# A change to a kernel

A Trainium2 kernel in Tile. Each change is traced through the code before it is run; then its result is given, and at the end why.

## The inputs

From the reference program:

~~~python
kernel_name = 'mk_adj_resnorm_d2_adj_1024_38a92d'
def setup_inputs(seed: int = 0):
    np.random.seed(seed)
    _w = jnp.asarray
    def _rec_inputs():
        import jax
        import jax.numpy as jnp
        _gk = jax.random.key(seed)
        x = -0.0003929 + 0.9999 * jax.random.normal(jax.random.fold_in(_gk, 1), (32, 512, 1024), jnp.float32)
        _w = (1.0 + jnp.arange(512, dtype=jnp.float32)) ** -0.5
        _w = _w / _w.mean()
        _pij = jnp.clip(0.0625 * _w[:, None] * _w[None, :], 0.0, 1.0)
        _a = jax.random.uniform(jax.random.fold_in(_gk, 2), (512, 512)) < _pij
        _a = jnp.logical_or(_a, jnp.swapaxes(_a, -1, -2))
        _a = jnp.logical_or(_a, jnp.eye(512, dtype=bool))
        _af = _a.astype(jnp.float32)
        _af = _af * jax.random.uniform(jax.random.fold_in(_gk, 3), (512, 512), jnp.float32, 0.05, 0.198159)
        adj = _af
        return x, adj
    x, adj = _rec_inputs()
    def _L0_gnn_setup():
        import jax, jax.numpy as jnp
        import numpy as np
        NEG_SLOPE = 0.01
        key = jax.random.key(seed)
        k1, k2, k3, k4, k5 = jax.random.split(key, 5)
        B, C, N, O = (32, 512, 1024, 512)
        x = jax.random.normal(k1, (B, C, N), dtype=jnp.float32)
        wq = jax.random.normal(k2, (C,), dtype=jnp.float32) * (1.0 / np.sqrt(C))
        wk = jax.random.normal(k3, (C,), dtype=jnp.float32) * (1.0 / np.sqrt(C))
        wm = jax.random.normal(k4, (O, C), dtype=jnp.float32) * (1.0 / np.sqrt(C))
        bm = jax.random.normal(k5, (O,), dtype=jnp.float32) * 0.01
        return {'x': x, 'wq': wq, 'wk': wk, 'wm': wm, 'bm': bm}
    _L0_gnn_all = _L0_gnn_setup()
    _L0_gnn_in = {k: v for k, v in _L0_gnn_all.items() if k in ('wq', 'wk', 'bm', )}
    del _L0_gnn_all
    def _L1_gnn_setup():
        import jax, jax.numpy as jnp
        import numpy as np
        DIM = 199
        K_HOP = 3
        def _khop_support(n, k):
            A = np.eye(n, dtype=np.float64)
            idx = np.arange(n)
            A[idx, (idx + 1) % n] = 1.0
            A[(idx + 1) % n, idx] = 1.0
            S = np.linalg.matrix_power(A, k)
            return (S > 0).astype(np.float32)
        key = jax.random.key(seed)
        kx, kk = jax.random.split(key)
        batch, n, f = (256, DIM, 1024)
        x = jax.random.normal(kx, (batch, n, f), dtype=jnp.float32)
        support = jnp.asarray(_khop_support(n, K_HOP))
        limit = float(np.sqrt(6.0 / (n + n)))
        kernel = jax.random.uniform(kk, (n, n), minval=-limit, maxval=limit, dtype=jnp.float32)
        bias = jnp.zeros((f,), dtype=jnp.float32)
        return {'x': x, 'support': support, 'kernel': kernel, 'bias': bias}
    _L1_gnn_all = _L1_gnn_setup()
    _L1_gnn_in = {k: v for k, v in _L1_gnn_all.items() if k in ('bias', )}
    del _L1_gnn_all
    return {
        "x": x,
        "adj": adj,
        "L0_gnn_wq": _L0_gnn_in["wq"],
        "L0_gnn_wk": _L0_gnn_in["wk"],
        "L0_gnn_bm": _L0_gnn_in["bm"],
        "L1_gnn_bias": _L1_gnn_in["bias"],
    }
~~~

## The kernel

This version passes the check below.

~~~python
from contextlib import ExitStack
import concourse.bass as bass
import concourse.tile as tile
from concourse import mybir
from concourse.masks import make_identity
from concourse._compat import with_exitstack
F32 = mybir.dt.float32
BF16 = mybir.dt.bfloat16
I8 = mybir.dt.int8
U32 = mybir.dt.uint32
AF = mybir.ActivationFunctionType
ALU = mybir.AluOpType
AX = mybir.AxisListType
NEG_SLOPE = 0.01
EPS = 1e-5
TINY = 2.0**-126
FAR = -1e30
@with_exitstack
def gat_gcn_resnorm_kernel(
    ctx: ExitStack,
    tc: tile.TileContext,
    x: bass.AP,
    adj: bass.AP,
    wq: bass.AP,
    wk: bass.AP,
    bm: bass.AP,
    bias: bass.AP,
    out: bass.AP,
):
    nc = tc.nc
    P = 128
    B, C, N = x.shape
    CT = C // P
    NT = N // P
    H = 512
    NH = N // H
    CE = C // 2 + 1
    ZW = C + 2
    G = P // 2
    RH = 60
    R = 2 * RH
    NB = N // R + 1
    LAST = N - (NB - 1) * R
    TL = 48
    NS = 2 * ((NB - 1) * RH + TL)
    const = ctx.enter_context(tc.tile_pool(name="const", bufs=1))
    xpool = ctx.enter_context(tc.tile_pool(name="xpool", bufs=12))
    tpool = ctx.enter_context(tc.tile_pool(name="tpool", bufs=2))
    ypool = ctx.enter_context(tc.tile_pool(name="ypool", bufs=4))
    vpool = ctx.enter_context(tc.tile_pool(name="vpool", bufs=4))
    junk = ctx.enter_context(tc.tile_pool(name="junk", bufs=1))
    small = ctx.enter_context(tc.tile_pool(name="small", bufs=3))
    ps_mm = ctx.enter_context(tc.tile_pool(name="ps_mm", bufs=3, space=bass.MemoryType.PSUM))
    ps_t = ctx.enter_context(tc.tile_pool(name="ps_t", bufs=1, space=bass.MemoryType.PSUM))
    dram = ctx.enter_context(tc.tile_pool(name="dram", bufs=1, space=bass.MemoryType.DRAM))
    ident = const.tile([P, P], F32, name="ident")
    make_identity(nc, ident)
    mhalf = const.tile([P, 1], F32, name="mhalf")
    nc.vector.memset(mhalf, -0.5)
    adj_sb = const.tile([P, CT, C], F32, name="adj_sb")
    nc.sync.dma_start(out=adj_sb, in_=adj.rearrange("(r p) c -> p r c", p=P))
    wq_sb = const.tile([P, CT], F32, name="wq_sb")
    nc.scalar.dma_start(out=wq_sb, in_=wq.rearrange("(t p) -> p t", p=P))
    wk_sb = const.tile([P, CT], F32, name="wk_sb")
    nc.scalar.dma_start(out=wk_sb, in_=wk.rearrange("(t p) -> p t", p=P))
    bm_sb = const.tile([P, CT], F32, name="bm_sb")
    nc.scalar.dma_start(out=bm_sb, in_=bm.rearrange("(t p) -> p t", p=P))
    bias_bc = const.tile([P, N], F32, name="bias_bc")
    nc.scalar.dma_start(out=bias_bc, in_=bias.partition_broadcast(P))
    tri = const.tile([P, 2, G], F32, name="tri")
    nc.vector.memset(tri, 1.0)
    for half in range(2):
        p0 = half * G
        nc.gpsimd.affine_select(
            out=tri[p0 : p0 + G, 0, :], in_=tri[p0 : p0 + G, 0, :], pattern=[[-2, G]],
            compare_op=ALU.is_ge, fill=0.0, base=half * RH, channel_multiplier=1,
        )
        nc.gpsimd.affine_select(
            out=tri[p0 : p0 + G, 1, :], in_=tri[p0 : p0 + G, 1, :], pattern=[[2, G]],
            compare_op=ALU.is_ge, fill=0.0, base=-2 - half * RH, channel_multiplier=-1,
        )
    nc.vector.memset(tri[:, :, 0:1], 1.0)
    for row, i in ((0, 0), (G, 1)):
        nc.vector.memset(tri[row : row + 1, i, :], 1.0)
        nc.vector.memset(tri[row : row + 1, 1 - i, :], 0.0)
    el = const.tile([P, 2], F32, name="el")
    nc.vector.memset(el[:, 0:1], 1.0)
    nc.vector.memset(el[:, 1:2], NEG_SLOPE)
    nc.vector.memset(el[0:1, :], 0.0)
    nc.vector.memset(el[G : G + 1, :], 0.0)
    nel = const.tile([P, 2], F32, name="nel")
    nc.vector.tensor_scalar(nel, el, -1.0, None, ALU.mult)
    first = const.tile([P, 2 * N - P], BF16, name="first")
    nc.vector.memset(first, TINY)
    nc.gpsimd.affine_select(
        out=first, in_=first, pattern=[[-1, 2 * N - P]], compare_op=ALU.is_ge,
        fill=0.0, base=N - P - 1, channel_multiplier=1,
    )
    zrow = const.tile([P, NT, ZW], F32, name="zrow")
    zs = const.tile([P, NB, ZW], F32, name="zs")
    nc.vector.memset(zs, 0.0)
    nc.vector.memset(zs[:, :, 0:1], FAR)
    nc.vector.memset(zs[:, :, C + 1 : ZW], 1.0)
    for row in (0, G):
        nc.vector.memset(zs[row : row + 1, :, C + 1 : ZW], 0.0)
    xs = {}
    def load(b, ct):
        xt = xpool.tile([P, N], F32, name=f"x_{b}_{ct}", tag="x")
        nc.sync.dma_start(out=xt, in_=x[b, ct * P : (ct + 1) * P, :])
        xs.setdefault(b, []).append(xt)
    for b in range(3):
        for ct in range(CT):
            load(b, ct)
    tdb = [dram.tile([3 * NS, ZW], F32, name=f"td{i}", tag=f"td{i}") for i in range(2)]
    for td in tdb:
        nc.sync.dma_start(
            out=td.rearrange("(s u) c -> s u c", u=3)[N:NS, 0, :], in_=zs[P + N - NS : P, 0, :]
        )
        odd = td.rearrange("(s w u) c -> s w (u c)", w=2, u=3)
        for r in range(0, NS // 2, P):
            n = min(P, NS // 2 - r)
            nc.sync.dma_start(
                out=odd[r : r + n, 1, ZW : 3 * ZW],
                in_=zs[0:n, 0:2, :].rearrange("p j c -> p (j c)"),
            )
    wmT = const.tile([P, CT, ZW], F32, name="wmT")
    for ct in range(CT):
        pt = ps_mm.tile([P, C], F32, name=f"pt_{ct}", tag="mm")
        for ot in range(CT):
            nc.tensor.transpose(
                pt[:, ot * P : (ot + 1) * P], adj_sb[:, ot, ct * P : (ct + 1) * P], ident
            )
        if ct % 2:
            nc.scalar.copy(wmT[:, ct, 1 : C + 1], pt)
        else:
            nc.vector.tensor_copy(wmT[:, ct, 1 : C + 1], pt)
    nc.vector.tensor_copy(wmT[:, :, 0], wq_sb)
    nc.vector.tensor_copy(wmT[:, :, C + 1], wk_sb)
    w1 = adj_sb
    nc.vector.tensor_tensor(w1, adj_sb, adj_sb, ALU.mult)
    for ct in range(CT):
        nc.vector.tensor_tensor(
            w1[:, ct, ct * P : (ct + 1) * P], w1[:, ct, ct * P : (ct + 1) * P], ident, ALU.add
        )
    lo, hi = slice(0, H), slice(H, N)
    nc.vector.tensor_tensor(bias_bc[:, hi], bias_bc[:, hi], bias_bc[:, lo], ALU.subtract)
    C2 = C // 2
    ws = const.tile([P, 3, CT // 2, C2], F32, name="ws")
    a11, a12 = w1[:, 0 : CT // 2, 0:C2], w1[:, CT // 2 : CT, 0:C2]
    a21, a22 = w1[:, 0 : CT // 2, C2:C], w1[:, CT // 2 : CT, C2:C]
    nc.vector.tensor_tensor(ws[:, 0], a21, a22, ALU.add)
    nc.vector.tensor_tensor(ws[:, 1], ws[:, 0], a11, ALU.subtract)
    nc.vector.tensor_tensor(ws[:, 2], a12, ws[:, 1], ALU.subtract)
    nc.vector.tensor_tensor(a21, a11, a21, ALU.subtract)
    quarters = {
        "A11": a11, "A12": a12, "A22": a22,
        "S1": ws[:, 0], "S2": ws[:, 1], "S3": a21, "S4": ws[:, 2],
    }
    lq = const.tile([P, 2 * NB * G], F32, name="lq")
    lw = lq.rearrange("p (k g) -> p k g", g=G)
    rows = const.tile([P, NT, 3 * ZW], F32, name="rows")
    room = {
        ("T1", 0): (5, 2), ("T2", 0): (5, 0), ("T2", 1): (5, 1),
        ("T1", 1): (6, 0), ("T3", 1): (6, 2), ("T3", 0): (6, 1),
        ("T4", 0): (7, 0), ("T4", 1): (7, 2),
    }
    info = {}
    ys = {}
    vs = {}
    ranks = {}
    due = {}
    us = {}
    ops = {}
    zps = {}
    tabs = {}
    tds = {}
    mixes = {}
    bws = {}
    qbs = {}
    tops = {}
    def project(b, nt, part):
        xb = xs[b]
        if part == 0:
            zps[b, nt] = ps_mm.tile([P, 2, H], F32, name=f"zp_{b}_{nt}", tag="mm")
        zp = zps[b, nt]
        for ct in range(part * CT // 2, (part + 1) * CT // 2):
            for h in range(2):
                nc.tensor.matmul(
                    zp[:, h, 0:CE],
                    xb[ct][:, nt * P : (nt + 1) * P],
                    wmT[:, ct, h * CE : (h + 1) * CE],
                    start=(ct == 0),
                    stop=(ct == CT - 1),
                )
        if part == 1:
            nc.scalar.copy(
                zrow[:, nt, :].rearrange("p (h c) -> p h c", h=2), zps.pop((b, nt))[:, :, 0:CE]
            )
    def peak(b):
        tops[b] = small.tile([P, 1], F32, name=f"q8_{b}", tag="q8")
        nc.vector.tensor_reduce(tops[b], zrow[:, :, 0], AX.X, ALU.max)
        kc = small.tile([P, NT], F32, name=f"kc_{b}", tag="kc")
        nc.vector.tensor_copy(kc, zrow[:, :, C + 1])
        nc.vector.memset(zrow[:, :, C + 1], 1.0)
        info[b] = kc
    def spread(b, to="lq"):
        pool, tag = (ps_mm, "mm") if to == "v" else (ps_t, "t")
        qb = pool.tile([P, N], F32, name=f"qb_{b}", tag=tag)
        for nt in range(NT):
            nc.tensor.transpose(
                qb[:, nt * P : (nt + 1) * P], zrow[:, nt, 0:1].to_broadcast([P, P]), ident
            )
        mx = ps_mm.tile([P, N], F32, name=f"mx_{b}", tag="mm")
        nc.tensor.transpose(mx[:, 0:P], tops.pop(b).to_broadcast([P, P]), ident)
        qmax = small.tile([P, 1], F32, name=f"qmax_{b}", tag="qmax")
        bw = small.tile([P, 2], F32, name=f"bw_{b}", tag="bw")
        nc.vector.tensor_reduce(qmax, mx[:, 0:P], AX.X, ALU.max)
        nc.vector.tensor_scalar(bw, nel, qmax, None, ALU.mult)
        if to == "v":
            qs = vpool.tile([P, N], F32, name=f"qs_{b}", tag="v")
            nc.scalar.copy(qs, qb)
            qb = qs
        else:
            qs = lq[:, 0:N]
            nc.scalar.copy(qs, qb)
        td = tdb[b % 2]
        rank = small.tile([P, NT], F32, name=f"rank_{b}", tag="rank")
        ranki = small.tile([P, NT], U32, name=f"ranki_{b}", tag="ranki")
        sgn = small.tile([P, NT], F32, name=f"sgn_{b}", tag="sgn")
        ranks[b] = (rank, ranki)
        tds[b] = td
        bws[b] = bw
        info[b] = (qs, info[b], sgn, qmax)
        qbs[b] = qb
    def place(b, nt):
        rank, ranki = ranks[b]
        qs = qbs[b]
        o = N - P - nt * P
        lt = junk.tile([P, N], I8, name=f"lt_{b}_{nt}", tag="lt")
        nc.vector.scalar_tensor_tensor(
            lt, qs, zrow[:, nt, 0:1], first[:, o : o + N],
            ALU.subtract, ALU.is_lt, accum_out=rank[:, nt : nt + 1],
        )
        nc.vector.tensor_scalar(ranki[:, nt : nt + 1], rank[:, nt : nt + 1], 3.0, None, ALU.mult)
    def send(b, nt):
        td, ranki = tds[b], ranks[b][1]
        sc = nc.gpsimd.indirect_dma_start(
            out=td[:, :],
            out_offset=bass.IndirectOffsetOnAxis(ap=ranki[:, nt : nt + 1], axis=0),
            in_=zrow[:, nt, :],
            in_offset=None,
            bounds_check=3 * N - 3,
            oob_is_err=False,
        )
        tc.declare_no_dep(sc.ins, group=f"sc_{b}", reason="ranks are distinct")
        tc.add_to_no_dep_group(f"sc_{b}", sc.ins)
    def order(b, nt):
        place(b, nt)
        send(b, nt)
    def count(b, nt):
        qs, kc, sgn, qmax = info[b]
        sg = junk.tile([P, N], I8, name=f"sg_{b}_{nt}", tag="sg")
        nc.scalar.activation(
            sg, qs, AF.Sign, bias=kc[:, nt : nt + 1], accum_out=sgn[:, nt : nt + 1]
        )
    def share(b):
        qs, kc, sgn, qmax = info[b]
        half = small.tile([P, NT], U32, name=f"half_{b}", tag="half")
        nc.vector.tensor_scalar(half, sgn, -0.25, 0.25 * N - 0.25, ALU.mult, ALU.add)
        idx = small.tile([P, NT], U32, name=f"idx_{b}", tag="idx")
        nc.vector.tensor_scalar(idx, half, 2.0, None, ALU.mult)
        t = small.tile([P, 2, NT], F32, name=f"tk_{b}", tag="tk")
        nc.vector.tensor_scalar(t[:, 0, :], kc, qmax, 0.0, ALU.add, ALU.min)
        nc.vector.tensor_scalar(t[:, 1, :], kc, qmax, 0.0, ALU.add, ALU.max)
        tl = small.tile([P, NT], F32, name=f"tl_{b}", tag="tl")
        nc.vector.scalar_tensor_tensor(tl, t[:, 0, :], NEG_SLOPE, t[:, 1, :], ALU.mult, ALU.add)
        ac = small.tile([P, NT, 3], F32, name=f"ac_{b}", tag="ac")
        nc.scalar.activation(ac[:, :, 1], t[:, 0, :], AF.Exp, scale=1.0 - NEG_SLOPE)
        nc.scalar.activation(ac[:, :, 2], t[:, 1, :], AF.Exp, scale=NEG_SLOPE - 1.0)
        info[b] = (idx, ac, kc, tl)
    def fetch(b):
        zd = tds[b].rearrange("(s u) c -> s u c", u=3)
        full = zd[0 : (NB - 1) * R, 0, :].rearrange("(j q p) c -> q p j c", q=2, p=RH)
        for half in range(2):
            r = (NB - 1) * R + half * RH
            n = min(RH, N - r)
            nc.sync.dma_start(
                out=zs[half * G + 1 : half * G + 1 + n, NB - 1, :], in_=zd[r : r + n, 0, :]
            )
        for j0, j1 in ((0, 2), (NB - 2, NB - 1), (2, NB - 2)):
            for half in range(2):
                nc.sync.dma_start(
                    out=zs[half * G + 1 : half * G + 1 + RH, j0:j1, :],
                    in_=full[half, :, j0:j1, :],
                )
    def weigh(b, part):
        bw = bws[b]
        if part == 0:
            w = small.tile([P, 2, NB], F32, name=f"w_{b}", tag="w")
            tabs[b] = w
        w = tabs[b]
        some = ((NB - 2, NB), (0, 2)) if part == 0 else ((0, NB - 2), (2, NB))
        for i, (j0, j1) in enumerate(some):
            nc.scalar.activation(
                w[:, i, j0:j1], zs[:, j0:j1, 0], AF.Exp,
                bias=bw[:, i : i + 1], scale=el[:, i : i + 1],
            )
        for i, (j0, j1) in enumerate(some):
            if part == 1:
                j0, j1 = max(j0, 1), min(j1, NB - 1)
            k = j0 - 1 if i == 0 else NB - 1 + j0
            nc.vector.tensor_tensor(
                lw[:, k : k + j1 - j0],
                tri[:, i, :].unsqueeze(1).to_broadcast([P, j1 - j0, G]),
                w[:, i, j0:j1].unsqueeze(2).to_broadcast([P, j1 - j0, G]),
                ALU.mult,
            )
        if part == 1:
            ends = w.rearrange("p i j -> p (i j)")[:, 0 : 2 * NB : 2 * NB - 1]
            nc.vector.tensor_tensor(
                lw[:, 2 * NB - 2 :], tri, ends.unsqueeze(2).to_broadcast([P, 2, G]), ALU.mult
            )
    def table(b, step, by=nc.gpsimd, pool=ps_t):
        td = tds[b].rearrange("(s w u) c -> s w u c", w=2, u=3)
        tp = pool.tile([P, 2, H], F32, name=f"tp_{b}_{step}", tag="t" if pool is ps_t else "mm")
        js = (NB - 1 - step, step)
        ks = (js[0] - 1 if js[0] else 2 * NB - 2, 2 * NB - 1 if js[1] == NB - 1 else NB - 1 + js[1])
        for h in range(2):
            for i, j in enumerate(js):
                nc.tensor.matmul(
                    tp[i * G : (i + 1) * G, h, 0:CE], lw[:, ks[i], :],
                    zs[:, j, h * CE : (h + 1) * CE], start=True, stop=True,
                )
        ts = tpool.tile([P, ZW], F32, name=f"ts_{b}_{step}", tag="ts")
        nc.scalar.copy(ts.rearrange("p (h c) -> p h c", h=2), tp[:, :, 0:CE])
        for i, j in enumerate(js):
            to = j - 1 + 2 * i
            if 0 <= to < NB and i == 0:
                by.tensor_copy(zs[0:1, to, 1:ZW], ts[0:1, 1:ZW])
            elif 0 <= to < NB:
                nc.scalar.copy(zs[G : G + 1, to, 1:ZW], ts[G : G + 1, 1:ZW])
        for i, j in enumerate(js):
            n = RH if j < NB - 1 else TL
            nc.sync.dma_start(
                out=td[j * RH : j * RH + n, 0, 1 + i, :], in_=ts[i * G + 1 : i * G + 1 + n, :]
            )
    def pick(b, mt):
        idx = info[b][0]
        nc.gpsimd.indirect_dma_start(
            out=rows[:, mt, :],
            out_offset=None,
            in_=tds[b].rearrange("(s u) c -> s (u c)", u=3),
            in_offset=bass.IndirectOffsetOnAxis(ap=idx[:, mt : mt + 1], axis=0),
            bounds_check=N,
            oob_is_err=False,
        )
    def own(b, k0=0, k1=NT):
        idx, ac, kc, tl = info[b]
        if k0 == 0:
            g = rows.rearrange("p k (u c) -> p k u c", u=3)
            ra = small.tile([P, NT, 3], F32, name=f"ra_{b}", tag="ra")
            mixes[b] = (g, ra)
        g, ra = mixes[b]
        n, ks = k1 - k0, slice(k0, k1)
        t = small.tile([P, NT], F32, name=f"s_{b}_{k0}", tag="s")[:, 0:n]
        nc.vector.tensor_tensor(t, g[:, ks, 0, 0], kc[:, ks], ALU.add)
        nc.vector.scalar_tensor_tensor(t, t, NEG_SLOPE, t, ALU.mult, ALU.max)
        nc.vector.tensor_tensor(t, t, tl[:, ks], ALU.subtract)
        nc.scalar.activation(ac[:, ks, 0], t, AF.Exp)
    def norm(b, k0=0, k1=NT):
        idx, ac, kc, tl = info[b]
        g, ra = mixes[b]
        n, ks = k1 - k0, slice(k0, k1)
        den = small.tile([P, NT], F32, name=f"den_{b}_{k0}", tag="den")[:, 0:n]
        nc.vector.tensor_tensor(ra[:, ks], g[:, ks, :, C + 1], ac[:, ks], ALU.mult)
        nc.vector.tensor_reduce(den, ra[:, ks], AX.X, ALU.add)
        nc.vector.reciprocal(den, den)
        nc.vector.tensor_tensor(
            ra[:, ks], ac[:, ks], den.unsqueeze(2).to_broadcast([P, n, 3]), ALU.mult
        )
    def shares(b, k0=0, k1=NT):
        own(b, k0, k1)
        norm(b, k0, k1)
    def scale(b, some):
        g, ra = mixes[b]
        for k in some:
            u = g[:, k, 1, 1 : C + 1]
            nc.scalar.activation(u, u, AF.Copy, scale=ra[:, k, 1:2])
    def gain(b, some):
        g, ra = mixes[b]
        for k in some:
            u = g[:, k, 1, 1 : C + 1]
            for i in (2, 0):
                nc.vector.scalar_tensor_tensor(
                    u, g[:, k, i, 1 : C + 1], ra[:, k, i : i + 1], u, ALU.mult, ALU.add
                )
            us.setdefault(b, []).append(u)
    def stats(key, t):
        who = "_".join(str(i) for i in key)
        st = small.tile([P, NH, 6], F32, name=f"st_{who}", tag="st")
        for h in range(NH):
            nc.vector.bn_stats(st[:, h, :], t[:, h * H : (h + 1) * H])
        mv = small.tile([P, 2], F32, name=f"mv_{who}", tag="mv")
        nc.vector.bn_aggr(mv, st)
        due[key] = [t, mv]
    def root(*key):
        mv = due[key][1]
        rs = small.tile([P, 1], F32, name="rs_" + "_".join(str(i) for i in key), tag="rs")
        nc.gpsimd.tensor_scalar(rs, mv[:, 1:2], EPS, None, ALU.add)
        nc.gpsimd.tensor_tensor(rs, rs, mhalf, ALU.pow)
        due[key].append(rs)
    def shift(*key):
        t, mv, rs = due[key]
        nb = small.tile([P, 1], F32, name="nb_" + "_".join(str(i) for i in key), tag="nb")
        nc.vector.scalar_tensor_tensor(nb, mv[:, 0:1], -1.0, rs, ALU.mult, ALU.mult)
        due[key].append(nb)
    def apply(*key, by=None):
        t, mv, rs, nb = due.pop(key)
        if by is None:
            nc.scalar.activation(t, t, AF.Identity, bias=nb, scale=rs)
        else:
            by.tensor_scalar(t, t, rs, nb, ALU.mult, ALU.add)
    def turn(b, ot):
        ub = us[b]
        op = ps_mm.tile([P, N], F32, name=f"op_{b}_{ot}", tag="mm")
        for mt in range(NT):
            nc.tensor.transpose(
                op[:, mt * P : (mt + 1) * P], ub[mt][:, ot * P : (ot + 1) * P], ident
            )
        t = ypool.tile([P, N], F32, name=f"y_{b}_{ot}", tag="y")
        nc.scalar.activation(t, op, AF.Relu, bias=bm_sb[:, ot : ot + 1])
        ys.setdefault(b, []).append(t)
    def join(b, ot):
        if ot > 0:
            shift(0, b, ot - 1)
        t = ys[b][ot]
        nc.vector.tensor_tensor(t, t, xs[b][ot], ALU.add)
        stats((0, b, ot), t)
        if ot > 0:
            apply(0, b, ot - 1)
    def sums(b, *some):
        yt = ys[b]
        for name, a in some:
            k, u = room[name, a]
            t = rows[:, k, u * ZW : u * ZW + H]
            t1, t2 = [rows[:, k, u * ZW : u * ZW + H] for k, u in (room["T1", a], room["T2", a])]
            y1, y2 = yt[a], yt[CT // 2 + a]
            of, less = {
                "T1": (y1[:, hi], y1[:, lo]), "T2": (y2[:, hi], t1),
                "T3": (y2[:, hi], y1[:, hi]), "T4": (y2[:, lo], t2),
            }[name]
            (nc.gpsimd if a and name != "T1" else nc.vector).tensor_tensor(t, of, less, ALU.subtract)
    def layer1(b):
        yt = ys[b]
        def part(name, a):
            if name[0] == "Y":
                return yt[(CT // 2) * (name[1] == "2") + a][:, lo if name[2] == "1" else hi]
            k, u = room[name, a]
            return rows[:, k, u * ZW : u * ZW + H]
        def make(w, y, m):
            if m == 0 or b == B - 1 and w in ("S4", "A12"):
                ops[b, w] = ps_mm.tile([P, 2, H], F32, name=f"o{w}_{b}_{m}", tag="mm")
            for a in range(CT // 2):
                nc.tensor.matmul(
                    ops[b, w][:, m, :], quarters[w][:, a, m * P : (m + 1) * P], part(y, a),
                    start=(a == 0), stop=(a == CT // 2 - 1),
                )
        def read(mt, half, w, m, *of):
            if (b, mt) not in vs:
                vs[b, mt] = vpool.tile([P, N], F32, name=f"v_{b}_{mt}", tag="v")
            x0 = ops[b, w][:, m, :] if w else vs[b, mt][:, half]
            x1 = bias_bc[:, half] if not of else vs[b, of[0]][:, of[1]]
            nc.vector.tensor_tensor(vs[b, mt][:, half], x0, x1, ALU.add)
        mul, get = [], {}
        for w, y in (
            ("A11", "Y11"), ("S1", "T1"), ("S2", "T2"), ("S3", "T3"),
            ("A22", "T4"), ("S4", "Y22"), ("A12", "Y21"),
        ):
            for m in range(2):
                mul.append(lambda w=w, y=y, m=m: make(w, y, m))
        for m in range(2):
            u, v = m, 2 + m
            for name, what in (
                ("c1", (u, lo, "A11", m)),
                ("c5", (v, hi, "S1", m)),
                ("u2", (u, hi, "S2", m, u, lo)),
                ("u3", (v, lo, "S3", m, u, hi)),
                ("u4", (u, hi, None, m, v, hi)),
                ("22", (v, hi, None, m, v, lo)),
                ("21", (v, lo, "A22", m, v, lo)),
                ("12", (u, hi, "S4", m, u, hi)),
                ("11", (u, lo, "A12", m, u, lo)),
            ):
                get[name, m] = lambda what=what: read(*what)
        def reads(*names):
            for name in names:
                for m in range(2):
                    get[name, m]()
        return mul, get, reads
    def stats1(b, *some):
        for mt in some:
            stats((1, b, mt), vs[b, mt])
    def roots(b, *some):
        for mt in some:
            root(1, b, mt)
    def ready(b, *some):
        for mt in some:
            shift(1, b, mt)
        for mt in some:
            apply(1, b, mt)
            store(b, mt)
    def store(b, mt):
        nc.sync.dma_start(out=out[b, mt * P : (mt + 1) * P, :], in_=vs.pop((b, mt)))
    def rest(b, after):
        mul, get, reads = layer1(b)
        names = (("c1",), ("c5",), ("u2",), ("u3", "u4", "22"), ("21",), ("12",), ("11",))
        for i in range(len(mul)):
            mul[i]()
            if i == 0:
                sums(b, ("T2", 0), ("T2", 1), ("T3", 1), ("T3", 0), ("T4", 1), ("T4", 0))
            for name in names[i // 2]:
                if b == B - 1 and i > 9:
                    get[name, i % 2]()
                elif i % 2:
                    reads(name)
            after(i)
    def last(b):
        parts = {}
        def half(mt, h):
            if mt not in parts:
                parts[mt] = small.tile([P, NH, 6], F32, name=f"st_1_{b}_{mt}", tag="st")
            nc.vector.bn_stats(parts[mt][:, h, :], vs[b, mt][:, h * H : (h + 1) * H])
        def whole(mt):
            t = vs[b, mt]
            mv = small.tile([P, 2], F32, name=f"mv_1_{b}_{mt}", tag="mv")
            nc.vector.bn_aggr(mv, parts[mt])
            due[1, b, mt] = [t, mv]
            root(1, b, mt)
            shift(1, b, mt)
            t, mv, rs, nb = due.pop((1, b, mt))
            nc.scalar.activation(t[:, lo], t[:, lo], AF.Identity, bias=nb, scale=rs)
            nc.vector.tensor_scalar(t[:, hi], t[:, hi], rs, nb, ALU.mult, ALU.add)
            for some in (lo, hi):
                nc.sync.dma_start(out=out[b, mt * P : (mt + 1) * P, some], in_=t[:, some])
        def after(i):
            if i in (0, 2):
                stats1(b - 1, i, i + 1)
                roots(b - 1, i, i + 1)
                ready(b - 1, i, i + 1)
            if i == 9:
                stats1(b, 2, 3)
                roots(b, 2, 3)
            if i == 10:
                half(0, 1)
            if i == 11:
                half(1, 1)
                ready(b, 2, 3)
            if i in (12, 13):
                half(i - 12, 0)
                whole(i - 12)
        rest(b, after)
    def phase(s, mid, new):
        mul, get, reads = layer1(s)
        def rank(*some):
            for nt in some:
                place(new, nt)
                count(new, nt)
        mul[0]()
        mul[1]()
        rank(0, 1)
        sums(s, ("T2", 0), ("T2", 1), ("T3", 1))
        pick(mid, 0)
        pick(mid, 1)
        mul[2]()
        mul[3]()
        rank(2)
        sums(s, ("T3", 0), ("T4", 1))
        get["c1", 0]()
        for nt in range(3):
            send(new, nt)
            pick(mid, nt + 2)
        rank(3)
        get["c1", 1]()
        sums(s, ("T4", 0))
        mul[4]()
        mul[5]()
        rank(4, 5)
        pick(mid, 5)
        send(new, 3)
        reads("c5")
        mul[6]()
        mul[7]()
        rank(6)
        pick(mid, 6)
        send(new, 4)
        send(new, 5)
        get["u2", 0]()
        rank(7)
        get["u2", 1]()
        mul[8]()
        mul[9]()
        pick(mid, 7)
        send(new, 6)
        send(new, 7)
        fetch(new)
        reads("u3", "u4", "22")
        mul[10]()
        mul[11]()
        reads("21")
        mul[12]()
        mul[13]()
        shares(mid, 0, NT // 2)
        scale(mid, range(NT // 2))
        reads("12")
        gain(mid, (0, 1))
        reads("11")
        gain(mid, (2, 3))
    def begin():
        for z in range(NT):
            project(0, z, 0)
            project(0, z, 1)
        peak(0)
        spread(0, "v")
        for nt in range(NT):
            order(0, nt)
        fetch(0)
        for z in range(NT):
            if z == NT - 2:
                weigh(0, 0)
            if z == NT - 1:
                weigh(0, 1)
            project(1, z, 0)
            if z == NT - 1:
                table(0, 0)
            project(1, z, 1)
            count(0, z)
        table(0, 1)
        share(0)
        peak(1)
        spread(1, "v")
        for z in range(NT):
            step = 2 * z + 2
            for nt in range(2 * z, 2 * z + 2):
                if nt < NT:
                    place(1, nt)
            project(2, z, 0)
            if step < NB:
                table(0, step)
            if z < NT // 2:
                send(1, 2 * z)
            project(2, z, 1)
            if step + 1 < NB:
                table(0, step + 1)
            if z < NT // 2:
                send(1, 2 * z + 1)
            if z == NT // 2 - 1:
                for mt in range(NT):
                    pick(0, mt)
                fetch(1)
            if z >= NT // 2 - 1:
                for nt in range(2 * z - 6, min(2 * z - 4, NT)):
                    count(1, nt)
        share(1)
        peak(2)
    def opening():
        shares(0, 0, NT // 2)
        scale(0, range(NT // 2))
        gain(0, range(NT // 2))
        weigh(1, 0)
        table(1, 0)
        shares(0, NT // 2, NT)
        scale(0, range(NT // 2, NT))
        table(1, 1)
        gain(0, (4, 5))
        weigh(1, 1)
        table(1, 2)
        gain(0, (6, 7))
        for ot in range(CT):
            turn(0, ot)
            if ot == CT - 1:
                sums(0, ("T1", 0), ("T1", 1))
            table(1, 3 + ot)
            join(0, ot)
            root(0, 0, ot)
            load(3, ot)
        table(1, NB - 2, pool=ps_mm)
        spread(2)
        table(1, NB - 1, pool=ps_mm)
        shift(0, 0, CT - 1)
        apply(0, 0, CT - 1)
        phase(0, 1, 2)
    def slot(s):
        new, mid, old = s + 2, s + 1, s - 1
        tz = NT // 2
        for z in range(NT):
            step, ot = 2 * (z - tz), z - tz
            if z == NT - 1:
                turn(s, CT - 1)
                sums(s, ("T1", 0), ("T1", 1))
            project(new, z, 0)
            if step >= 0:
                table(mid, step)
            if ot == 0:
                roots(old, 0, 1)
            if ot > 0:
                root(0, s, ot - 1)
            if ot == 2:
                roots(old, 2, 3)
            if z == NT - 1:
                join(s, CT - 1)
            if 0 <= ot < CT - 1:
                turn(s, ot)
            project(new, z, 1)
            if z == 0:
                shares(s, NT // 2, NT)
                scale(s, (4, 5))
                gain(s, (4, 5))
            if z == 1:
                scale(s, (6, 7))
                gain(s, (6,))
            if z == 2:
                weigh(mid, 0)
                gain(s, (7,))
            if z == 3:
                stats1(old, 0, 1)
            if step == 0:
                weigh(mid, 1)
            if step >= 0:
                table(mid, step + 1, pool=ps_mm if z == NT - 1 else ps_t)
            if step == 4:
                share(mid)
            if 0 <= ot < CT - 1:
                join(s, ot)
            if ot == 0:
                for mt in (0, 1):
                    shift(1, old, mt)
                    apply(1, old, mt, by=nc.vector)
                    store(old, mt)
            if ot == 1:
                stats1(old, 2, 3)
            if ot == 2:
                for mt in (2, 3):
                    shift(1, old, mt)
            if new + 1 < B and z >= tz:
                load(new + 1, ot)
        root(0, s, CT - 1)
        peak(new)
        spread(new)
        table(mid, NB - 1, pool=ps_mm)
        shift(0, s, CT - 1)
        apply(0, s, CT - 1)
        for mt in (2, 3):
            apply(1, old, mt)
            store(old, mt)
        phase(s, mid, new)
    def end():
        s, mid, old = B - 2, B - 1, B - 3
        shares(s, NT // 2, NT)
        scale(s, range(NT // 2, NT))
        gain(s, (4, 5))
        weigh(mid, 0)
        table(mid, 0)
        gain(s, (6,))
        table(mid, 1)
        gain(s, (7,))
        weigh(mid, 1)
        for ot in range(CT):
            turn(s, ot)
            if ot == CT - 1:
                sums(s, ("T1", 0), ("T1", 1))
            table(mid, 2 + ot)
            join(s, ot)
            root(0, s, ot)
        shift(0, s, CT - 1)
        apply(0, s, CT - 1)
        share(mid)
        def after(i):
            if i in (0, 2, 4):
                table(mid, CT + 2 + i // 2)
            if i in (0, 2):
                stats1(old, i, i + 1)
                roots(old, i, i + 1)
                ready(old, i, i + 1)
            if i == 5:
                for mt in range(6):
                    pick(mid, mt)
            if i in (7, 9):
                pick(mid, 6 + (i - 7) // 2)
            if i == 11:
                shares(mid, 0, NT // 2)
                scale(mid, range(NT // 2))
                gain(mid, range(NT // 2))
        rest(s, after)
        shares(mid, NT // 2, NT)
        scale(mid, range(NT // 2, NT))
        gain(mid, range(NT // 2, NT))
        for ot in range(CT):
            turn(mid, ot)
            if ot == CT - 1:
                sums(mid, ("T1", 0), ("T1", 1))
            join(mid, ot)
            root(0, mid, ot)
        shift(0, mid, CT - 1)
        apply(0, mid, CT - 1)
        last(mid)
    with tc.manual_schedule():
        begin()
        opening()
        for s in range(1, B - 2):
            slot(s)
        end()
_INS = ["x", "adj", "L0_gnn_wq", "L0_gnn_wk", "L0_gnn_bm", "L1_gnn_bias"]
_OUTS = [((32, 512, 1024), "float32")]
def kernel(**inputs):
    import numpy as _np
    import concourse.bacc as _bacc
    import concourse.tile as _tile
    from concourse import mybir as _mybir
    from concourse.bass_utils import run_bass_kernel_spmd as _run
    nc = _bacc.Bacc("TRN2", target_bir_lowering=False, num_devices=1)
    arrays, args = {}, []
    for name in _INS:
        a = _np.ascontiguousarray(inputs[name])
        arrays[f"in_{name}_dram"] = a
        args.append(nc.dram_tensor(f"in_{name}_dram", a.shape, _mybir.dt.from_np(a.dtype), kind="ExternalInput").ap())
    for i, (shape, dtype) in enumerate(_OUTS):
        dt = _mybir.dt.from_np(_np.dtype(dtype))
        args.append(nc.dram_tensor(f"out_{i}_dram", shape, dt, kind="ExternalOutput").ap())
    with _tile.TileContext(nc) as tc:
        gat_gcn_resnorm_kernel(tc, *args)
    r = _run(nc, [arrays], core_ids=[0])
    got = tuple(r.results[0][f"out_{i}_dram"] for i in range(len(_OUTS)))
    return got[0]
~~~

## The check

Each version is built for the chip and then run in the instruction-level simulator with its race detector on. The run must end, and the outputs must be finite and agree with the reference within bounds. A version can fail by a data race, a semaphore race, a deadlock, NaN or inf, wrong values, a read of memory that it has not written, or a refusal by the build. The simulator fills memory that was never written with NaN and refuses most reads of bytes that still belong to an earlier tile. Tile gives a tile its slot at its first write; tiles of one tag take their slots in the order in which the code first writes them, while other ready work may be reordered; a deadlock over slots is found when the kernel is built.

## Change 1, to the kernel above

~~~diff
--- before.py
+++ after.py
@@ -45,11 +45,12 @@
     NS = 2 * ((NB - 1) * RH + TL)
     const = ctx.enter_context(tc.tile_pool(name="const", bufs=1))
     xpool = ctx.enter_context(tc.tile_pool(name="xpool", bufs=12))
-    tpool = ctx.enter_context(tc.tile_pool(name="tpool", bufs=2))
+    tpool = ctx.enter_context(tc.tile_pool(name="tpool", bufs=3))
     ypool = ctx.enter_context(tc.tile_pool(name="ypool", bufs=4))
     vpool = ctx.enter_context(tc.tile_pool(name="vpool", bufs=4))
     junk = ctx.enter_context(tc.tile_pool(name="junk", bufs=1))
     small = ctx.enter_context(tc.tile_pool(name="small", bufs=3))
+    single = ctx.enter_context(tc.tile_pool(name="single", bufs=1))
     ps_mm = ctx.enter_context(tc.tile_pool(name="ps_mm", bufs=3, space=bass.MemoryType.PSUM))
     ps_t = ctx.enter_context(tc.tile_pool(name="ps_t", bufs=1, space=bass.MemoryType.PSUM))
     dram = ctx.enter_context(tc.tile_pool(name="dram", bufs=1, space=bass.MemoryType.DRAM))
@@ -224,24 +225,26 @@
             qs = lq[:, 0:N]
             nc.scalar.copy(qs, qb)
         td = tdb[b % 2]
-        rank = small.tile([P, NT], F32, name=f"rank_{b}", tag="rank")
-        ranki = small.tile([P, NT], U32, name=f"ranki_{b}", tag="ranki")
-        sgn = small.tile([P, NT], F32, name=f"sgn_{b}", tag="sgn")
+        rank = single.tile([P, NT], F32, name=f"rank_{b}", tag="rank")
+        ranki = single.tile([P, NT], U32, name=f"ranki_{b}", tag="ranki")
+        sgn = single.tile([P, NT], F32, name=f"sgn_{b}", tag="sgn")
         ranks[b] = (rank, ranki)
         tds[b] = td
         bws[b] = bw
         info[b] = (qs, info[b], sgn, qmax)
         qbs[b] = qb
-    def place(b, nt):
+    def place(b, *some):
         rank, ranki = ranks[b]
         qs = qbs[b]
-        o = N - P - nt * P
-        lt = junk.tile([P, N], I8, name=f"lt_{b}_{nt}", tag="lt")
-        nc.vector.scalar_tensor_tensor(
-            lt, qs, zrow[:, nt, 0:1], first[:, o : o + N],
-            ALU.subtract, ALU.is_lt, accum_out=rank[:, nt : nt + 1],
-        )
-        nc.vector.tensor_scalar(ranki[:, nt : nt + 1], rank[:, nt : nt + 1], 3.0, None, ALU.mult)
+        for nt in some:
+            o = N - P - nt * P
+            lt = junk.tile([P, N], I8, name=f"lt_{b}_{nt}", tag="lt")
+            nc.vector.scalar_tensor_tensor(
+                lt, qs, zrow[:, nt, 0:1], first[:, o : o + N],
+                ALU.subtract, ALU.is_lt, accum_out=rank[:, nt : nt + 1],
+            )
+        n0, n1 = some[0], some[-1] + 1
+        nc.vector.tensor_scalar(ranki[:, n0:n1], rank[:, n0:n1], 3.0, None, ALU.mult)
     def send(b, nt):
         td, ranki = tds[b], ranks[b][1]
         sc = nc.gpsimd.indirect_dma_start(
@@ -254,9 +257,6 @@
         )
         tc.declare_no_dep(sc.ins, group=f"sc_{b}", reason="ranks are distinct")
         tc.add_to_no_dep_group(f"sc_{b}", sc.ins)
-    def order(b, nt):
-        place(b, nt)
-        send(b, nt)
     def count(b, nt):
         qs, kc, sgn, qmax = info[b]
         sg = junk.tile([P, N], I8, name=f"sg_{b}_{nt}", tag="sg")
@@ -265,16 +265,16 @@
         )
     def share(b):
         qs, kc, sgn, qmax = info[b]
-        half = small.tile([P, NT], U32, name=f"half_{b}", tag="half")
+        half = single.tile([P, NT], U32, name=f"half_{b}", tag="half")
         nc.vector.tensor_scalar(half, sgn, -0.25, 0.25 * N - 0.25, ALU.mult, ALU.add)
-        idx = small.tile([P, NT], U32, name=f"idx_{b}", tag="idx")
+        idx = single.tile([P, NT], U32, name=f"idx_{b}", tag="idx")
         nc.vector.tensor_scalar(idx, half, 2.0, None, ALU.mult)
-        t = small.tile([P, 2, NT], F32, name=f"tk_{b}", tag="tk")
+        t = single.tile([P, 2, NT], F32, name=f"tk_{b}", tag="tk")
         nc.vector.tensor_scalar(t[:, 0, :], kc, qmax, 0.0, ALU.add, ALU.min)
         nc.vector.tensor_scalar(t[:, 1, :], kc, qmax, 0.0, ALU.add, ALU.max)
-        tl = small.tile([P, NT], F32, name=f"tl_{b}", tag="tl")
+        tl = single.tile([P, NT], F32, name=f"tl_{b}", tag="tl")
         nc.vector.scalar_tensor_tensor(tl, t[:, 0, :], NEG_SLOPE, t[:, 1, :], ALU.mult, ALU.add)
-        ac = small.tile([P, NT, 3], F32, name=f"ac_{b}", tag="ac")
+        ac = single.tile([P, NT, 3], F32, name=f"ac_{b}", tag="ac")
         nc.scalar.activation(ac[:, :, 1], t[:, 0, :], AF.Exp, scale=1.0 - NEG_SLOPE)
         nc.scalar.activation(ac[:, :, 2], t[:, 1, :], AF.Exp, scale=NEG_SLOPE - 1.0)
         info[b] = (idx, ac, kc, tl)
@@ -296,7 +296,7 @@
     def weigh(b, part):
         bw = bws[b]
         if part == 0:
-            w = small.tile([P, 2, NB], F32, name=f"w_{b}", tag="w")
+            w = single.tile([P, 2, NB], F32, name=f"w_{b}", tag="w")
             tabs[b] = w
         w = tabs[b]
         some = ((NB - 2, NB), (0, 2)) if part == 0 else ((0, NB - 2), (2, NB))
@@ -358,11 +358,11 @@
         idx, ac, kc, tl = info[b]
         if k0 == 0:
             g = rows.rearrange("p k (u c) -> p k u c", u=3)
-            ra = small.tile([P, NT, 3], F32, name=f"ra_{b}", tag="ra")
+            ra = single.tile([P, NT, 3], F32, name=f"ra_{b}", tag="ra")
             mixes[b] = (g, ra)
         g, ra = mixes[b]
         n, ks = k1 - k0, slice(k0, k1)
-        t = small.tile([P, NT], F32, name=f"s_{b}_{k0}", tag="s")[:, 0:n]
+        t = single.tile([P, NT], F32, name=f"s_{b}_{k0}", tag="s")[:, 0:n]
         nc.vector.tensor_tensor(t, g[:, ks, 0, 0], kc[:, ks], ALU.add)
         nc.vector.scalar_tensor_tensor(t, t, NEG_SLOPE, t, ALU.mult, ALU.max)
         nc.vector.tensor_tensor(t, t, tl[:, ks], ALU.subtract)
@@ -371,7 +371,7 @@
         idx, ac, kc, tl = info[b]
         g, ra = mixes[b]
         n, ks = k1 - k0, slice(k0, k1)
-        den = small.tile([P, NT], F32, name=f"den_{b}_{k0}", tag="den")[:, 0:n]
+        den = single.tile([P, NT], F32, name=f"den_{b}_{k0}", tag="den")[:, 0:n]
         nc.vector.tensor_tensor(ra[:, ks], g[:, ks, :, C + 1], ac[:, ks], ALU.mult)
         nc.vector.tensor_reduce(den, ra[:, ks], AX.X, ALU.add)
         nc.vector.reciprocal(den, den)
@@ -430,14 +430,18 @@
         t = ypool.tile([P, N], F32, name=f"y_{b}_{ot}", tag="y")
         nc.scalar.activation(t, op, AF.Relu, bias=bm_sb[:, ot : ot + 1])
         ys.setdefault(b, []).append(t)
-    def join(b, ot):
+    def add(b, ot):
+        t = ys[b][ot]
+        nc.vector.tensor_tensor(t, t, xs[b][ot], ALU.add)
+    def settle(b, ot):
         if ot > 0:
             shift(0, b, ot - 1)
-        t = ys[b][ot]
-        nc.vector.tensor_tensor(t, t, xs[b][ot], ALU.add)
-        stats((0, b, ot), t)
+        stats((0, b, ot), ys[b][ot])
         if ot > 0:
             apply(0, b, ot - 1)
+    def join(b, ot):
+        add(b, ot)
+        settle(b, ot)
     def sums(b, *some):
         yt = ys[b]
         for name, a in some:
@@ -449,7 +453,7 @@
                 "T1": (y1[:, hi], y1[:, lo]), "T2": (y2[:, hi], t1),
                 "T3": (y2[:, hi], y1[:, hi]), "T4": (y2[:, lo], t2),
             }[name]
-            (nc.gpsimd if a and name != "T1" else nc.vector).tensor_tensor(t, of, less, ALU.subtract)
+            nc.vector.tensor_tensor(t, of, less, ALU.subtract)
     def layer1(b):
         yt = ys[b]
         def part(name, a):
@@ -467,7 +471,8 @@
                 )
         def read(mt, half, w, m, *of):
             if (b, mt) not in vs:
-                vs[b, mt] = vpool.tile([P, N], F32, name=f"v_{b}_{mt}", tag="v")
+                pool, tag = (xpool, "x") if b >= B - 2 else (vpool, "v")
+                vs[b, mt] = pool.tile([P, N], F32, name=f"v_{b}_{mt}", tag=tag)
             x0 = ops[b, w][:, m, :] if w else vs[b, mt][:, half]
             x1 = bias_bc[:, half] if not of else vs[b, of[0]][:, of[1]]
             nc.vector.tensor_tensor(vs[b, mt][:, half], x0, x1, ALU.add)
@@ -517,7 +522,7 @@
         for i in range(len(mul)):
             mul[i]()
             if i == 0:
-                sums(b, ("T2", 0), ("T2", 1), ("T3", 1), ("T3", 0), ("T4", 1), ("T4", 0))
+                sums(b, ("T2", 0), ("T2", 1), ("T3", 0), ("T3", 1), ("T4", 0), ("T4", 1))
             for name in names[i // 2]:
                 if b == B - 1 and i > 9:
                     get[name, i % 2]()
@@ -531,11 +536,12 @@
                 parts[mt] = small.tile([P, NH, 6], F32, name=f"st_1_{b}_{mt}", tag="st")
             nc.vector.bn_stats(parts[mt][:, h, :], vs[b, mt][:, h * H : (h + 1) * H])
         def whole(mt):
-            t = vs[b, mt]
+            half(mt, 0)
             mv = small.tile([P, 2], F32, name=f"mv_1_{b}_{mt}", tag="mv")
             nc.vector.bn_aggr(mv, parts[mt])
-            due[1, b, mt] = [t, mv]
+            due[1, b, mt] = [vs[b, mt], mv]
             root(1, b, mt)
+        def done(mt):
             shift(1, b, mt)
             t, mv, rs, nb = due.pop((1, b, mt))
             nc.scalar.activation(t[:, lo], t[:, lo], AF.Identity, bias=nb, scale=rs)
@@ -543,10 +549,11 @@
             for some in (lo, hi):
                 nc.sync.dma_start(out=out[b, mt * P : (mt + 1) * P, some], in_=t[:, some])
         def after(i):
-            if i in (0, 2):
-                stats1(b - 1, i, i + 1)
-                roots(b - 1, i, i + 1)
-                ready(b - 1, i, i + 1)
+            if i in (5, 7):
+                ready(b - 1, i - 5, i - 4)
+            if i in (3, 5):
+                stats1(b - 1, i - 3, i - 2)
+                roots(b - 1, i - 3, i - 2)
             if i == 9:
                 stats1(b, 2, 3)
                 roots(b, 2, 3)
@@ -556,52 +563,53 @@
                 half(1, 1)
                 ready(b, 2, 3)
             if i in (12, 13):
-                half(i - 12, 0)
                 whole(i - 12)
         rest(b, after)
+        done(0)
+        done(1)
     def phase(s, mid, new):
         mul, get, reads = layer1(s)
         def rank(*some):
+            place(new, *some)
             for nt in some:
-                place(new, nt)
                 count(new, nt)
         mul[0]()
         mul[1]()
-        rank(0, 1)
-        sums(s, ("T2", 0), ("T2", 1), ("T3", 1))
         pick(mid, 0)
         pick(mid, 1)
+        rank(0, 1)
+        send(new, 0)
+        send(new, 1)
+        sums(s, ("T2", 0), ("T2", 1))
         mul[2]()
         mul[3]()
-        rank(2)
-        sums(s, ("T3", 0), ("T4", 1))
+        pick(mid, 2)
+        pick(mid, 3)
         get["c1", 0]()
-        for nt in range(3):
-            send(new, nt)
-            pick(mid, nt + 2)
-        rank(3)
+        rank(2, 3)
+        send(new, 2)
+        send(new, 3)
+        pick(mid, 4)
+        sums(s, ("T3", 0), ("T3", 1))
         get["c1", 1]()
-        sums(s, ("T4", 0))
         mul[4]()
         mul[5]()
+        sums(s, ("T4", 0), ("T4", 1))
+        pick(mid, 5)
         rank(4, 5)
-        pick(mid, 5)
-        send(new, 3)
+        send(new, 4)
+        send(new, 5)
         reads("c5")
         mul[6]()
         mul[7]()
-        rank(6)
         pick(mid, 6)
-        send(new, 4)
-        send(new, 5)
-        get["u2", 0]()
-        rank(7)
-        get["u2", 1]()
+        rank(6, 7)
+        send(new, 6)
+        send(new, 7)
+        reads("u2")
         mul[8]()
         mul[9]()
         pick(mid, 7)
-        send(new, 6)
-        send(new, 7)
         fetch(new)
         reads("u3", "u4", "22")
         mul[10]()
@@ -621,8 +629,10 @@
             project(0, z, 1)
         peak(0)
         spread(0, "v")
-        for nt in range(NT):
-            order(0, nt)
+        for nt in range(0, NT, 2):
+            place(0, nt, nt + 1)
+            send(0, nt)
+            send(0, nt + 1)
         fetch(0)
         for z in range(NT):
             if z == NT - 2:
@@ -640,9 +650,8 @@
         spread(1, "v")
         for z in range(NT):
             step = 2 * z + 2
-            for nt in range(2 * z, 2 * z + 2):
-                if nt < NT:
-                    place(1, nt)
+            if 2 * z < NT:
+                place(1, 2 * z, 2 * z + 1)
             project(2, z, 0)
             if step < NB:
                 table(0, step)
@@ -656,34 +665,36 @@
             if z == NT // 2 - 1:
                 for mt in range(NT):
                     pick(0, mt)
+                nc.vector.tensor_copy(zs[32:33, 0, 0:1], rows[32:33, NT // 2 - 1, 0:1])
                 fetch(1)
             if z >= NT // 2 - 1:
                 for nt in range(2 * z - 6, min(2 * z - 4, NT)):
                     count(1, nt)
-        share(1)
-        peak(2)
-    def opening():
-        shares(0, 0, NT // 2)
-        scale(0, range(NT // 2))
+            if z == NT - 2:
+                shares(0, 0, NT // 2)
+                scale(0, range(NT // 2))
         gain(0, range(NT // 2))
         weigh(1, 0)
+    def opening():
         table(1, 0)
+        peak(2)
+        table(1, 1)
+        weigh(1, 1)
         shares(0, NT // 2, NT)
         scale(0, range(NT // 2, NT))
-        table(1, 1)
         gain(0, (4, 5))
-        weigh(1, 1)
         table(1, 2)
         gain(0, (6, 7))
+        table(1, 3)
+        share(1)
         for ot in range(CT):
             turn(0, ot)
             if ot == CT - 1:
                 sums(0, ("T1", 0), ("T1", 1))
-            table(1, 3 + ot)
+            table(1, 4 + ot, pool=ps_t if ot < CT - 1 else ps_mm)
             join(0, ot)
             root(0, 0, ot)
             load(3, ot)
-        table(1, NB - 2, pool=ps_mm)
         spread(2)
         table(1, NB - 1, pool=ps_mm)
         shift(0, 0, CT - 1)
@@ -702,14 +713,17 @@
                 table(mid, step)
             if ot == 0:
                 roots(old, 0, 1)
-            if ot > 0:
-                root(0, s, ot - 1)
+            if ot == 1:
+                root(0, s, 0)
             if ot == 2:
                 roots(old, 2, 3)
             if z == NT - 1:
-                join(s, CT - 1)
+                add(s, CT - 1)
             if 0 <= ot < CT - 1:
                 turn(s, ot)
+            if z == NT - 1:
+                shift(0, s, CT - 2)
+                apply(0, s, CT - 2)
             project(new, z, 1)
             if z == 0:
                 shares(s, NT // 2, NT)
@@ -731,6 +745,8 @@
                 share(mid)
             if 0 <= ot < CT - 1:
                 join(s, ot)
+                if ot > 0:
+                    root(0, s, ot)
             if ot == 0:
                 for mt in (0, 1):
                     shift(1, old, mt)
@@ -743,8 +759,9 @@
                     shift(1, old, mt)
             if new + 1 < B and z >= tz:
                 load(new + 1, ot)
+        peak(new)
+        stats((0, s, CT - 1), ys[s][CT - 1])
         root(0, s, CT - 1)
-        peak(new)
         spread(new)
         table(mid, NB - 1, pool=ps_mm)
         shift(0, s, CT - 1)
@@ -777,23 +794,21 @@
         def after(i):
             if i in (0, 2, 4):
                 table(mid, CT + 2 + i // 2)
-            if i in (0, 2):
-                stats1(old, i, i + 1)
-                roots(old, i, i + 1)
-                ready(old, i, i + 1)
+            if i in (5, 7):
+                ready(old, i - 5, i - 4)
+            if i in (3, 5):
+                stats1(old, i - 3, i - 2)
+                roots(old, i - 3, i - 2)
             if i == 5:
                 for mt in range(6):
                     pick(mid, mt)
             if i in (7, 9):
                 pick(mid, 6 + (i - 7) // 2)
-            if i == 11:
-                shares(mid, 0, NT // 2)
-                scale(mid, range(NT // 2))
-                gain(mid, range(NT // 2))
         rest(s, after)
-        shares(mid, NT // 2, NT)
-        scale(mid, range(NT // 2, NT))
-        gain(mid, range(NT // 2, NT))
+        for k in (0, NT // 2):
+            shares(mid, k, k + NT // 2)
+            scale(mid, range(k, k + NT // 2))
+            gain(mid, range(k, k + NT // 2))
         for ot in range(CT):
             turn(mid, ot)
             if ot == CT - 1:
~~~

### Trace

1. The diff in order.
- `tpool` goes from 2 to 3 buffers. A new pool `single` (bufs=1) takes tags rank, ranki, sgn, half, idx, tk, tl, ac, w, ra, s, den.
- `place` takes several columns and writes `ranki[:, n0:n1]` once; `order` goes.
- `join` splits into `add` and `settle`; `sums` is all on `nc.vector`.
- `read` takes `xpool` tag x for b >= 30.
- `rest`, `last` and `phase` are reordered: sums, picks of `rows`, sends to `td`, stats tags.
- `begin` gains `tensor_copy(zs[32:33, 0, 0:1], rows[32:33, 3, 0:1])` and early `shares(0, 0, 4)`; `opening` moves `peak(2)`, `share(1)` and the tables.
- `slot` moves roots, `add`, stats and `peak`; `end` moves old stats and mid's shares.

2. Space, in bytes per partition.
- const: ident 512, adj_sb 8192, bias_bc 4096, tri 512, first 3840, zrow 16448, zs 18504, wmT 8224, ws 6144, lq 4608, rows 49344, little tiles 68. Sum 120492.
- xpool 49152, tpool 3 x 2056 = 6168, ypool 16384, vpool 16384, junk 2048. Running sum 210628.
- small keeps q8, kc, qmax, bw, st, mv, rs, nb; rounded to 32 this is 288 x 3 = 864. single is 608. Rounding elsewhere adds about 220.
- Total 212320. The Trainium skill's SBUF page gives about 208 KiB usable, 212992 bytes. The old version stood near 211456. It fits with about 500 to spare, assuming 32-byte rounding.

3. Does a one-buffer tag get its next first write while the old tile still has readers later in the code?
- sgn: `count(0)`, `share(0)`, then `count(1)` from z=3, `share(1)` in `opening`, then `count(2)` in `phase`. Disjoint.
- idx, half: `share(1)` follows all `pick(0, mt)`. In a slot, `share(mid)` is at z=6; the previous idx was last used in the previous phase.
- ac, tl: `shares(0, 4, 8)` stands before `share(1)` in `opening`; `shares(s, 4, 8)` at z=0 precedes `share(mid)` at z=6.
- ra: `gain(s, (7,))` at z=2 ends it; `shares(mid, 0, 4)` is in `phase`. In `end`, s's gains precede mid's shares.
- w: `weigh(0, 1)` precedes `weigh(1, 0)`. s, den, tk are used up in their own function. ranki of the next batch follows the previous batch's eight sends.
No later reader blocks a first write.

4. `place(new, 0, 1)`: n0=0, n1=2; both accum columns are written before the multiply. Middle (4, 5), last (6, 7): contiguous. Each `send` follows its pair, so no unwritten index is used.

5. Is T data in `rows` overwritten by a pick too early in `phase`? T1,0 and both T2 are in row 5; T1,1 and T3 in row 6; T4 in row 7.
- T2 is written before `mul[4]`; T3 before `mul[6]`; T4, which reads T2, stands before `pick(mid, 5)`, itself after `mul[5]`.
- `pick(mid, 6)` follows `mul[7]`, and `pick(mid, 7)` follows `mul[9]`.
All readers come first in the code, so Tile's tracked WAR orders them. In `end`, picks 0..5 come at i=5, 6 at i=7, 7 at i=9: the same condition holds.

6. The new copy into zs at z=3. `table(0, 8)` (step 2*3+2=8) is issued earlier in that trip and is the last reader of batch 0's zs. The copied source is row 3, written by `pick(0, 3)`, just issued. Then `fetch(1)` writes zs rows 1..60 of block 0, covering row 32 column 0. So the stray value is replaced before `weigh(1, 0)`. Rows 0 and 64, the carries, are untouched. Could the wait cycle? Picks need `share(0)` and the table writes, all earlier; none needs a later vector instruction.

7. Tables of batch 1 against lq. `weigh(1, 0)` fills k 6, 7, 8, 9; step 0 uses k 7, 8 and step 1 uses 6, 9. `weigh(1, 1)` precedes step 2. Steps 2, 3 follow, then 4..7 in the ot loop. `spread(2)` overwrites lq columns 0..1023, k 0..15; step 8 uses k 16 and 17, columns 1024..1151. Every step 0..8 occurs once and intact. PSUM: step 7 takes ps_mm, leaving ps_t for `qb_2`, which holds it through `phase`.

8. `peak(2)` now precedes `share(1)`. kc_0, kc_1, kc_2 hold three slots; kc_3 comes in slot 1, after `shares(0, 4, 8)`. `share(1)` reads kc_1, not zrow. zrow is complete for batch 2 and has no pending batch 1 send left to issue.

9. Three-slot stats tags in a slot. z=3: mv o0, o1. z=4: s0, then o0, o1 retire. z=5: root s0, `join(s, 1)` shifts s0, makes s1, applies s0, roots s1; then o2, o3: three mv live. z=6: rs s1, o2, o3, three live. `join(s, 2)` shifts s1 before mv_s2 and applies s1 before rs_s2. z=7: nb o2, o3, s2; `apply(0, s, 2)` frees s2. Afterwards stats, root, shift of s3 make three again. Each shift has its root earlier: root s2 follows `join(s, 2)`. No fourth tile is required. T1 sums at z=7 read y 0 and 1, applied at joins 1 and 2.

10. The tail. In `end`, x_30 and x_31 hold eight of 12 slots and x_29's four are free after slot 29's joins, so v_30 fits while v_29 stays in vpool until i=5 and 7. v_31 takes slots left by x_30. In `last`, `ready(30, 0, 1)` at i=5 precedes stats of 2, 3; at i=9 v 2, 3 are complete after "21". `half(0, 1)` at i=10 follows "12" for m=0; `whole(0)` at i=12 follows "11" for m=0 and runs `half(0, 0)`. `done` then shifts and stores both. The due lists hold t, mv, rs, nb as unpacked.

11. Engines: `sums` on VectorE with SBUF operands over the same 128 partitions is legal; the copy starts both operands at partition 32, one quadrant.

12. Forecast: no fault found. The riskiest access is the stray write to zs[32, 0, 0], closed by `fetch(1)` covering rows 1..60 of that block. The SBUF margin is narrow, about 500 bytes. A pass is expected.

Verdict before the run: it passes the check (chance of passing: 88 in 100).

### Result

The version passed the check. It also gave the right result on a Trainium2 chip.

## Why change 1 passed

A near version deadlocked:

~~~text
DeadlockException: Deadlock detected!
Tile mv_1_29_3_18149 (needed by I-18150, InstBNStatsAggregate from kernel.py::404) is waiting for a slot of tag 'mv' of pool 'small' (bufs=3); all of that tag's slots are held by mv_1_29_0_18112, mv_1_29_1_18117, mv_1_29_2_18144.
Tile oA12_30_0_18222 (needed by I-18223, InstMatmult from kernel.py::468) is waiting for a slot of tag 'mm' of pool 'ps_mm' (bufs=3); all of that tag's slots are held by oA22_30_0_18205, oS3_30_0_18183, oS4_30_0_18215.
If the tiles on a line above must be live at the same time, raise bufs= for their tag or give some of them another tag.
  line 844, in kernel: with _tile.TileContext(nc) as tc:
~~~

From that version to this one:

~~~diff
--- before.py
+++ after.py
@@ -550,9 +550,9 @@
                 nc.sync.dma_start(out=out[b, mt * P : (mt + 1) * P, some], in_=t[:, some])
         def after(i):
+            if i in (5, 7):
+                ready(b - 1, i - 5, i - 4)
             if i in (3, 5):
                 stats1(b - 1, i - 3, i - 2)
                 roots(b - 1, i - 3, i - 2)
-            if i in (5, 7):
-                ready(b - 1, i - 5, i - 4)
             if i == 9:
                 stats1(b, 2, 3)
@@ -595,6 +595,6 @@
         mul[4]()
         mul[5]()
+        sums(s, ("T4", 0), ("T4", 1))
         pick(mid, 5)
-        sums(s, ("T4", 0), ("T4", 1))
         rank(4, 5)
         send(new, 4)
@@ -795,9 +795,9 @@
             if i in (0, 2, 4):
                 table(mid, CT + 2 + i // 2)
+            if i in (5, 7):
+                ready(old, i - 5, i - 4)
             if i in (3, 5):
                 stats1(old, i - 3, i - 2)
                 roots(old, i - 3, i - 2)
-            if i in (5, 7):
-                ready(old, i - 5, i - 4)
             if i == 5:
                 for mt in range(6):
~~~

The place where the near version broke is the three-slot `mv` tag in the delayed layer-1 normalisation at the end. The change separates `stats1` and `roots` from `ready` by two trips, so two pairs of statistics meet at i=5.

An `mv` tile is last read by `shift`, inside `ready`. At i=3 `mv` for rows 0 and 1 is written. At i=5 `ready(old, i - 5, i - 4)` stands first, so both are released before rows 2 and 3 take their slots: two live at most. The original kernel ran `stats1`, `roots` and `ready` on one pair in the same trip, also two live.

The near version put `ready` after `stats1`. In `end`, with old = 29, row 3 was a fourth live `mv`. The message says exactly this: `mv_1_29_3_18149` waits while `mv_1_29_0`, `mv_1_29_1` and `mv_1_29_2` hold all three slots, and the `shift` that would release row 0 stands later in code order. The `mm` line likely follows from it: the vector reads that would release `oS3_30`, `oA22_30` and `oS4_30` also come after the blocked `bn_aggr`.

`last` has the same order for b - 1 = 30; the message does not reach its near form. The second hunk, in `phase`, mends something else: the near version placed `pick(mid, 5)`, which overwrites row 5 of `rows`, before the T4 sums that read T2 from that row. The message does not speak of it, since the build stopped at the deadlock. Two rules decide: slots are given in code order at first write, as stated under The check, and under `tc.manual_schedule()` each engine keeps the written order, so the blocked `bn_aggr` holds up the `shift` written after it; the message agrees with this.

The trace in hindsight. The forecast was right. Step 5 covered the order of the T4 sums and `pick(mid, 5)`. The deciding place was covered only in part: step 10 says "`ready(30, 0, 1)` at i=5 precedes stats of 2, 3", which is the right condition, but for `last` alone. For `end` it notes only that v_29 stays "until i=5 and 7" and never counts `mv_1_29_*`, where the near version stopped. Step 9 counted `mv` only inside a slot. Step 12 named the stray write to `zs`, not this order, as the riskiest access. Step 2 recounts to 212320 against about 212,800, about 500 bytes spare; it assumed 32-byte rounding, and the build settles that the space suffices.

To carry over. When a change delays the last reader of a rotating tile past a later trip's allocations, count the live tiles of that tag at each trip where both meet, in every function that carries the pattern, and check that the release stands before the new first writes.
